# A change to a kernel

A Trainium2 kernel in raw Bass. Each change is traced through the code before it is run; then its result is given, and at the end why.

## The inputs

The reference program's inputs, by name, type and shape:

~~~text
x: float32 [3125, 64]
src: int32 [103125]
dst: int32 [103125]
edge_attr_64: float32 [103125, 64]
L0_gnn_enc_node_w: float32 [64, 64]
L0_gnn_enc_node_b: float32 [64]
L0_gnn_enc_edge_w: float32 [64, 64]
L0_gnn_enc_edge_b: float32 [64]
L0_gnn_ln_g: float32 [4, 64]
L0_gnn_ln_b: float32 [4, 64]
L0_gnn_mlp1_w: float32 [4, 64, 128]
L0_gnn_mlp1_b: float32 [4, 128]
L0_gnn_mlp_ln_g: float32 [4, 128]
L0_gnn_mlp_ln_b: float32 [4, 128]
L0_gnn_mlp2_w: float32 [4, 128, 64]
L0_gnn_mlp2_b: float32 [4, 64]
L0_gnn_t: float32 [4]
~~~

## The kernel

This version passes the check below. Parts that the changes do not touch are left out, as marked.

~~~python
import concourse.bass as bass
from concourse import mybir
from contextlib import ExitStack
P = 128
F = 64
HID = 128
LAYERS = 4
NODES = 3125
EDGES = 103125
NT = -(-NODES // P)
NP_ROWS = NT * P
HALVES = 2
CH = 1024
KT = CH // P
BANK = 512
SLOTS = 3
XS = 4
SQ = 32
NSQ = CH // SQ
FB = F // SQ
NSTORE = P // SQ
EA = -(-EDGES // HALVES)
EB = EDGES - EA
COLS = -(-EA // BANK) * BANK
NCH = -(-COLS // CH)
ROWS = P // HALVES
RC = COLS // ROWS
SKIP = (COLS - EA) // P
BOUNDARY_ROW = NCH * CH * HALVES
ZERO_ROW = BOUNDARY_ROW + 1
TABLE_ROWS = BOUNDARY_ROW + 2
EPS_MSG = 1e-7
LN_EPS = 1e-5
BIG = 1.5e38
FAR = 1 << 20
GROUPS = [(0, 4), (4, 4), (8, 4), (12, 4), (16, 4), (20, 3), (23, 2)]
NG = len(GROUPS)
TG = 4
H0_GROUPS = [(0, 7), (7, 7), (14, 7), (21, 4)]
KEY_SLOTS = 3
KEEP_CHUNKS = 2
KEEP_SLOTS = 2
NKEEP = -(-NCH // KEEP_CHUNKS)
GB = 5
PIECES_1H = NT // GB
SPLIT = 2
PARTS = [(0, SPLIT), (SPLIT, PIECES_1H)]
CHOSEN = [c for c in range(NCH) if c % 2 == 0 and 4 <= c <= 48]
NB1H = len(CHOSEN)
EARLY = NB1H
PART_SCALE = [2.0 ** 14, 2.0 ** 13, 2.0 ** 11, 2.0 ** 7, 2.0 ** -1]
BANK_COLS = HALVES * BANK
SUB = NB1H * BANK_COLS // P
assert ROWS * RC == COLS and sum(n for _, n in GROUPS) == NT and sum(n for _, n in H0_GROUPS) == NT
def width(c):
    return min(CH, COLS - c * CH)
def tiles(c):
    return width(c) // P
def first_tile(c):
    return SKIP if c == 0 else 0
def one_hot_bank(layer, c):
    n = CHOSEN.index(c) if c in CHOSEN else None
    return None if layer == 0 and n is not None and n >= EARLY else n
def built_in(layer, n):
    return layer == (0 if n < EARLY else 1)
def banks_before(layer, n):
    return n if layer == 0 else EARLY + (layer - 1) * NB1H + n
def loads_before(layer, n):
    return n if layer == 1 else EARLY + (layer - 2) * NB1H + n
def gathered_tiles(layer, c):
    return tiles(c) if one_hot_bank(layer, c) is None else BANK // P
def part_of(i):
    return 0 if i < SPLIT else 1
def keep_chunks(b):
    return range(b * KEEP_CHUNKS, min((b + 1) * KEEP_CHUNKS, NCH))
GATHERS_UP_TO = []
# ... lines 77 to 81 left out
def gnn_kernel(nc, x_nodes, x_t, dst_stream, src_tiles, src_banks, attr_t, enc_node_w, enc_node_b, enc_edge_w, enc_edge_b,
# ... lines 83 to 86 left out
    ALU, ACT, AX = mybir.AluOpType, mybir.ActivationFunctionType, mybir.AxisListType
# ... lines 88 to 92 left out
    with ExitStack() as ctx:
        def sb(name, shape, dt=f32):
            return ctx.enter_context(nc.sbuf_tensor(name, shape, dt))
        def slots(name, n, shape, dt=f32):
            return [sb(f"{name}{s}", shape, dt) for s in range(n)]
        def sem(name):
            return ctx.enter_context(nc.semaphore(name))
        def sems(name, n):
            return [sem(f"{name}{s}") for s in range(n)]
# ... lines 102 to 111 left out
        w2_mean = sb("w2_mean", [HID, LAYERS])
        b2_mean = sb("b2_mean", [P, LAYERS])
        g1c = sb("g1c", [HID, LAYERS])
        b1c = sb("b1c", [HID, LAYERS])
        lng = sb("lng", [P, LAYERS, F])
        lnb = sb("lnb", [P, LAYERS, F])
        tcol = sb("tcol", [P, LAYERS])
        keep8 = slots("keep", KEEP_SLOTS, [P, KEEP_CHUNKS * CH], u8)
        one_hot = sb("one_hot", [P, PIECES_1H, GB, BANK_COLS], fp8)
        z_parts = sb("z_parts", [P, NT, 3, F], bf16)
        scale_of = sb("scale_of", [P, NT])
        bit_words = sb("bit_words", [P, GB], i32)
        idx = sb("idx", [P, NCH * KT * HALVES], i32)
# ... lines 125 to 142 left out
        x_sb = sb("x_sb", [P, NT, F])
        z_sb = sb("z_sb", [P, NT, F])
        h_sb = sb("h_sb", [P, NT, F])
        agg = sb("agg", [P, NT, 2 * F])
        shared = sb("shared", [P, 4 * TG * HID + 4 * TG * F])
        def carve(at, n, inner):
            return shared[:, at:at + TG * inner * n].rearrange("p (s t e) -> p s t e", s=n, e=inner)
# ... lines 150 to 153 left out
        BW = BANK_COLS // 4
# ... lines 155 to 162 left out
        sq2 = slots("sq2", 2, [P, TG, F])
        sq3 = [attr[2][:, s * TG * F:(s + 1) * TG * F].rearrange("p (t f) -> p t f", f=F) for s in range(2)]
        zn = slots("zn", 2, [P, TG, F])
        yn = [attr[s][:, 0:TG * F].rearrange("p (t f) -> p t f", f=F) for s in range(2)]
        var1, sd1, rstd1 = (slots(n, 2, [P, TG]) for n in ("var1", "sd1", "rstd1"))
        var2, sd2, rstd2 = (slots(n, 2, [P, TG]) for n in ("var2", "sd2", "rstd2"))
        var3, sd3, rstd3, mean3 = (slots(n, 2, [P, TG]) for n in ("var3", "sd3", "rstd3", "mean3"))
# ... lines 170 to 201 left out
        X = [ctx.enter_context(nc.psum_tensor(f"X{s}", [P, CH], f32)) for s in range(XS)]
# ... lines 203 to 206 left out
        def ends_at(layer):
            return X[(layer + 1) * NCH % XS][0:1, :]
# ... lines 209 to 223 left out
        z_ready, z_stored = sem("z_ready"), sem("z_stored")
# ... lines 225 to 231 left out
        ends_ready, ends_stored = sem("ends_ready"), sem("ends_stored")
        agg_gathered = sems("agg_gathered", NG)
        nb_ready = sem("nb_ready")
        node_step, in_ready, in_t, in_copied = sem("node_step"), sem("in_ready"), sem("in_t"), sem("in_copied")
        hidden_ready, var1_ready, sd1_ready = sem("hidden_ready"), sem("var1_ready"), sem("sd1_ready")
        hid_ready, hid_t, hid_copied, conv_ready = sem("hid_ready"), sem("hid_t"), sem("hid_copied"), sem("conv_ready")
        h_added, h_sq, var2_ready, sd2_ready = sem("h_added"), sem("h_sq"), sem("var2_ready"), sem("sd2_ready")
        zn_ready, y_ready, y_sq, var3_ready, sd3_ready = sem("zn_ready"), sem("y_ready"), sem("y_sq"), sem("var3_ready"), sem("sd3_ready")
        fin_ready, out_stored = sem("fin_ready"), sem("out_stored")
        block = ctx.enter_context(nc.Block())
        N_X, N_DST, N_CONST, N_PARAM = 3, 6, 3, 7
        PREP_CHUNKS = range(1, 1 + NT)
        @block.sync
        def _(sp):
# ... lines 246 to 248 left out
            for h in range(HALVES):
                sp.dma_start(dnow[h * ROWS:(h + 1) * ROWS, :], dst_now[h]).then_inc(dst_landed, 16)
                sp.dma_start(dbef[h * ROWS:(h + 1) * ROWS, :], dst_before[h]).then_inc(dst_landed, 16)
                sp.dma_start(last_i[:, h:h + 1], dst_stream[h:h + 1, COLS:COLS + 1].broadcast_to([P, 1])).then_inc(dst_landed, 16)
            sp.dma_start(idx[:, :], src_tiles).then_inc(idx_landed, 16)
            sp.wait_ge(consts_set, 1)
# ... lines 255 to 257 left out
            def load_attr(g):
                if g >= SLOTS:
                    sp.wait_ge(attr_used, g - SLOTS + 1)
                c = g % NCH
                sp.dma_start(attr[g % SLOTS][:, 0:width(c)], attr_t[c * P:(c + 1) * P, 0:width(c)])\
                    .then_inc(attr_landed[g % SLOTS], 16)
            def load_keep(k):
                layer, b = k // NKEEP, k % NKEEP
                if k >= KEEP_SLOTS:
                    layer_was, b_was = (k - KEEP_SLOTS) // NKEEP, (k - KEEP_SLOTS) % NKEEP
                    sp.wait_ge(pen_ready, layer_was * NCH + keep_chunks(b_was)[-1] + 1)
                at = b * KEEP_CHUNKS * CH
                n = sum(width(c) for c in keep_chunks(b))
                for h in range(HALVES):
                    sp.dma_start(keep8[k % KEEP_SLOTS][h * F:(h + 1) * F, 0:n],
                                 keep_stream[h][:, at:at + n].broadcast_to([F, n])).then_inc(keep_landed[k % KEEP_SLOTS], 16)
            def load_bits(n):
                if n == 0:
                    sp.wait_ge(bits_stored, 16)
                    sp.wait_ge(z_split, 1)
                if n >= 2:
                    sp.wait_ge(built, (n - 1) * PIECES_1H)
                if n >= EARLY:
                    sp.wait_ge(z_split, 2)
                sp.dma_start(bits_now[n % 2].bitcast(u8).rearrange("p (r c) -> p r c", c=BANK_COLS),
                             bits_dram[:, n * BANK_COLS:(n + 1) * BANK_COLS].unsqueeze(0)
                             .broadcast_to([P, PIECES_1H + 1, BANK_COLS])).then_inc(bits_landed[n % 2], 16)
            def store_part(n, part):
                a, b = PARTS[part]
                sp.wait_ge(built, n * PIECES_1H + b)
                sp.dma_start(one_hot_dram[n * P:(n + 1) * P, a:b], one_hot[:, a:b]).then_inc(hot_stored[part], 16)
# ... lines 289 to 366 left out
        def _(pool):
            nc.gpsimd.memset(ident[:, :], 0.0).then_inc(ident_set, 1)
            pool.wait_ge(ident_set, 1)
            nc.gpsimd.affine_select(out=ident[:, :], in_=ident[:, :], compare_op=ALU.not_equal, fill=1.0, base=0,
                                    pattern=[[-1, P]], channel_multiplier=1).then_inc(ident_set, 1)
            nc.gpsimd.iota(node_i[:, :], pattern=[[P, NT]], base=0, channel_multiplier=1).then_inc(pool_set, 1)
            nc.gpsimd.memset(gath[0][:, 0:SKIP * HALVES * F], 0.0).then_inc(pool_set, 1)
            pool.wait_ge(pool_set, 2)
            pool.wait_ge(ident_set, 2)
            def settle():
                pool.sem_inc(settled, 1)
            def gather_keys(i):
                if i == 0:
                    pool.wait_ge(rows_found, 1)
                    pool.wait_ge(keys_stored, 16)
                if i >= KEY_SLOTS:
                    pool.wait_ge(keys_counted, i - KEY_SLOTS + 1)
                settle()
                pool.indirect_dma_start(out=key_rows[i % KEY_SLOTS], out_offset=None, in_=keys_dram,
                                        in_offset=bass.IndirectOffsetOnAxis(ap=row_i[:, i:i + 1], axis=0))\
                    .then_inc(keys_gathered[i % KEY_SLOTS], 16)
            for layer in range(LAYERS):
                if layer == 0:
                    pool.wait_ge(idx_landed, 16)
                    pool.wait_ge(z_stored, 16 * len(H0_GROUPS))
                else:
                    pool.wait_ge(z_stored, 16 * (len(H0_GROUPS) + layer * NG))
                for c in range(NCH):
                    g = layer * NCH + c
                    s = g % SLOTS
                    if g >= SLOTS:
                        pool.wait_ge(x_ready, g - SLOTS + 1)
                    settle()
                    for n in range(first_tile(c) * HALVES, gathered_tiles(layer, c) * HALVES):
                        col = c * KT * HALVES + n
                        pool.indirect_dma_start(out=gath[s][:, n * F:(n + 1) * F], out_offset=None, in_=z_table,
                                                in_offset=bass.IndirectOffsetOnAxis(ap=idx[:, col:col + 1], axis=0))\
                            .then_inc(gathered[s], 16)
                    if layer == 0 and c in PREP_CHUNKS:
                        gather_keys(c - PREP_CHUNKS[0])
                pool.wait_ge(stored[0], 16 * NSTORE * ((layer + 1) * NCH // 2 + ((layer + 1) * NCH) % 2))
                pool.wait_ge(stored[1], 16 * NSTORE * ((layer + 1) * NCH // 2))
                pool.wait_ge(ends_stored, 16 * (layer + 1))
                if layer == 0:
                    pool.wait_ge(zero_stored, 16)
                    pool.wait_ge(pos_ready, 1)
                settle()
                for i, (t0, n) in enumerate(GROUPS):
                    for t in range(t0, t0 + n):
                        pool.indirect_dma_start(out=agg[:, t, :], out_offset=None, in_=rows_table,
                                                in_offset=bass.IndirectOffsetOnAxis(ap=pos_i[:, t:t + 1], axis=0))\
                            .then_inc(agg_gathered[i], 16)
        @block.tensor
        def _(pe):
# ... lines 421 to 432 left out
            def edge_product(layer, c):
                g = layer * NCH + c
                s = g % SLOTS
                pe.wait_ge(attr_landed[s], 16 * (g // SLOTS + 1))
                if g >= XS:
                    pe.wait_ge(num_ready, g - XS + 1)
                for b in range(0, width(c), BANK):
                    last = nc.tensor.matmul(X[g % XS][:, b:b + BANK], enc_edge2[:, :], attr[s][:, b:b + BANK],
                                            start=True, stop=False)
                last.then_inc(attr_used, 1)
            def add_by_one_hot(layer, c, part):
                x = X[(layer * NCH + c) % XS]
# ... lines 445 to 449 left out
                for i in range(*PARTS[part]):
                    if built_in(layer, n):
                        pe.wait_ge(built, n * PIECES_1H + i + 1)
                    for k in range(GB):
                        for third in range(3):
                            for h in range(HALVES):
                                last = nc.tensor.matmul(x[h * F:(h + 1) * F, BANK:CH], z_parts[:, i * GB + k, third, :],
                                                        one_hot[:, i, k, h * BANK:(h + 1) * BANK], start=False,
                                                        stop=(i * GB + k == NT - 1 and third == 2))
                    last.then_inc(used, 1)
            def add_rows(layer, c):
                g = layer * NCH + c
                s = g % SLOTS
                pe.wait_ge(gathered[s], 16 * GATHERS_UP_TO[g])
                for k in range(gathered_tiles(layer, c)):
                    last = nc.tensor.matmul(X[g % XS][:, k * P:(k + 1) * P], gath[s][:, k * P:(k + 1) * P], ident[:, :],
                                            is_transpose=True, start=False, stop=((k + 1) * P % BANK == 0))
                last.then_inc(x_ready, 1)
            def turn_in(q, i, n):
                if q >= 2:
                    pe.wait_ge(in_copied, q - 1)
                for k in range(n):
                    nc.tensor.matmul(in_bank[q % 2][0:F, k * P:(k + 1) * P], z_sb[:, GROUPS[i][0] + k, :], ident[:, :],
                                     is_transpose=True, start=k == 0, stop=False)
                pe.wait_ge(in_ready, q + 1)
                for k in range(n):
                    last = nc.tensor.matmul(in_bank[q % 2][0:F, k * P:(k + 1) * P], node_in[q % 2][:, k, :], ident[:, :],
                                            is_transpose=True, start=False, stop=k == n - 1)
                last.then_inc(in_t, 1)
            def hidden(q, i, n, layer):
                pe.wait_ge(in_copied, q + 1)
                for k in range(n):
                    last = nc.tensor.matmul(hid_bank[q % 2][:, k * HID:(k + 1) * HID], inT[q % 2][:, k * P:(k + 1) * P],
                                            w1[:, layer, :], start=True, stop=True)
                last.then_inc(hidden_ready, 1)
            def turn_hid(q, i, n):
                pe.wait_ge(hid_ready, q + 1)
                for k in range(n):
                    last = nc.tensor.transpose(turn_bank[q % 2][:, k * P:(k + 1) * P], hid[q % 2][:, k, :], ident[:, :])
                last.then_inc(hid_t, 1)
            def convolve(q, i, n, layer):
                pe.wait_ge(hid_copied, q + 1)
                for k in range(n):
                    last = nc.tensor.matmul(conv_bank[q % 2][:, k * F:(k + 1) * F], hidT[q % 2][:, k * P:(k + 1) * P],
                                            w2[:, layer, :], start=True, stop=True)
                last.then_inc(conv_ready, 1)
            for layer in range(LAYERS):
                if layer > 0:
                    pe.wait_ge(h_added, layer * NG)
                edge_product(layer, 0)
                edge_product(layer, 1)
# ... lines 501 to 514 left out
                for n in range(2):
                    last = nc.tensor.matmul(ends_at(layer)[:, (n + 1) * P:(n + 2) * P], state[g % 2][:, n, w - 1:w], ident[:, :],
                                            start=True, stop=True)
                last.then_inc(ends_t, 1)
                pe.wait_ge(ends_ready, layer + 1)
                if layer == 0:
                    pe.wait_ge(weights_ready, 1)
                for i in range(NG + 1):
                    q = layer * NG + i
                    if i < NG:
                        turn_in(q, i, GROUPS[i][1])
                    if i >= 1:
                        turn_hid(q - 1, i - 1, GROUPS[i - 1][1])
                    if i < NG:
                        hidden(q, i, GROUPS[i][1], layer)
                    if i >= 1:
                        convolve(q - 1, i - 1, GROUPS[i - 1][1], layer)
        @block.scalar
        def _(act):
            def penalties(layer, c):
                g = layer * NCH + c
                s = g % SLOTS
                w = width(c)
                k, at = layer * NKEEP + c // KEEP_CHUNKS, c % KEEP_CHUNKS * CH
                act.wait_ge(keep_landed[k % KEEP_SLOTS], 16 * HALVES * (k // KEEP_SLOTS + 1))
                if g >= SLOTS:
                    act.wait_ge(num_ready, g - SLOTS + 1)
                nc.scalar.activation(decay[s][:, 0:w], keep8[k % KEEP_SLOTS][:, at:at + w], ACT.Copy,
                                     scale=BIG, bias=-BIG).then_inc(pen_ready, 1)
            def messages(layer, c):
                g = layer * NCH + c
                s = g % SLOTS
                w = width(c)
                act.wait_ge(x_ready, g + 1)
                if g >= SLOTS:
                    act.wait_ge(weighted, g - SLOTS + 1)
                nc.scalar.activation(msg[s][:, 0:w], X[g % XS][:, 0:w], ACT.Relu, bias=edge_bias[:, :]).then_inc(msg_ready, 1)
                act.wait_ge(msg_ready, g + 1)
                nc.scalar.activation(X[g % XS][:, 0:w], msg[s][:, 0:w], ACT.Copy, scale=tcol[:, layer:layer + 1])\
                    .then_inc(tm_ready, 1)
# ... lines 555 to 567 left out
            def load_part(layer, n, part):
                a, b = PARTS[part]
                act.wait_ge(used, (banks_before(layer, n) - 1) * PIECES_1H + b)
                if layer <= 2:
                    act.wait_ge(hot_stored[part], 16 * (EARLY if layer == 1 else NB1H))
                act.dma_start(one_hot[:, a:b].bitcast(f32), one_hot_dram[n * P:(n + 1) * P, a:b].bitcast(f32)).then_inc(hot_landed[part], 16)
            def denominators(layer, i):
                t, n = GROUPS[i]
                act.wait_ge(agg_gathered[i], 16 * n * (layer + 1))
                nc.scalar.activation(nb[(layer * NG + i) % 2][:, 0:n, :].rearrange("p t (f j) -> p t f j", f=FB),
                                     agg_parts[:, t:t + n, :, 0, :], ACT.Copy, bias=1e-16)\
                    .then_inc(nb_ready, 1)
            def copy_in(q, n):
                act.wait_ge(in_t, q + 1)
                nc.scalar.activation(inT[q % 2][0:F, 0:n * P], in_bank[q % 2][0:F, 0:n * P], ACT.Copy).then_inc(in_copied, 1)
            def square_hidden(q, n):
                act.wait_ge(hidden_ready, q + 1)
                for k in range(n):
                    last = nc.scalar.activation(sq1[q % 2][:, k, :], hid_bank[q % 2][:, k * HID:(k + 1) * HID], ACT.Square,
                                                accum_out=var1[q % 2][:, k:k + 1])
                last.then_inc(var1_ready, 1)
            def deviation(count, ready, var, sd, n, scale, done):
                act.wait_ge(ready, count)
                nc.scalar.activation(sd[:, 0:n], var[:, 0:n], ACT.Sqrt, bias=eps_col[:, :], scale=scale).then_inc(done, 1)
            def copy_hid(q, n, layer):
                act.wait_ge(hid_t, q + 1)
                nc.scalar.activation(hidT[q % 2][:, 0:n * P], turn_bank[q % 2][:, 0:n * P], ACT.Relu,
                                     bias=b1c[:, layer:layer + 1], scale=g1c[:, layer:layer + 1]).then_inc(hid_copied, 1)
            def square_h(q, t, n):
                act.wait_ge(h_added, q + 1)
                nc.scalar.activation(sq2[q % 2][:, 0:n, :], h_sb[:, t:t + n, :], ACT.Square).then_inc(h_sq, 1)
            def write_z(q, t, n):
                act.wait_ge(zn_ready, q + 1)
                nc.scalar.activation(z_sb[:, t:t + n, :], zn[q % 2][:, 0:n, :], ACT.Relu).then_inc(z_ready, 1)
            def square_y(i, n):
                act.wait_ge(y_ready, i + 1)
                nc.scalar.activation(sq3[i % 2][:, 0:n, :], yn[i % 2][:, 0:n, :], ACT.Square).then_inc(y_sq, 1)
            for i, (t, n) in enumerate(H0_GROUPS):
                act.wait_ge(h0_ready, i + 1)
                nc.scalar.activation(z_sb[:, t:t + n, :], h0_bank[i][:, 0:n * F].rearrange("p (t f) -> p t f", f=F), ACT.Copy)\
                    .then_inc(h0_copied, 1)
            act.wait_ge(consts_landed, 16 * N_CONST)
            act.wait_ge(consts_set, 5)
            for layer in range(LAYERS):
                for c in range(NCH):
                    if c == 0:
                        penalties(layer, 0)
                        if layer == 0:
                            act.wait_ge(t_landed, 16)
                    messages(layer, c)
                    exponents(layer, c)
                    if c < NCH - 1:
                        penalties(layer, c + 1)
                    if layer > 0:
                        for part in range(len(PARTS)):
                            n = -1 if c == 0 else one_hot_bank(layer, c + 2 - part)
                            if n is not None and n + 1 < NB1H and not built_in(layer, n + 1):
                                load_part(layer, n + 1, part)
                act.wait_ge(ends_shifted, layer + 1)
                nc.scalar.activation(ends_exp[:, :], ends_shift[:, :], ACT.Exp).then_inc(ends_exped, 1)
                g, c = layer * NCH + NCH - 1, NCH - 1
                act.wait_ge(rows_ready, g + 1)
                n = NSQ if layer == 0 else width(c) // SQ
                for a in range(NSTORE // 2, NSTORE):
# ... lines 632 to 634 left out
                if layer == 0:
                    act.wait_ge(params_landed, 16 * N_PARAM)
                denominators(layer, 0)
                for i in range(NG + 3):
                    q = layer * NG + i
                    if 1 <= i <= NG:
                        deviation(q, var1_ready, var1[(q - 1) % 2], sd1[(q - 1) % 2], GROUPS[i - 1][1], 1.0 / HID, sd1_ready)
                    if i < NG:
                        copy_in(q, GROUPS[i][1])
                    if 2 <= i <= NG + 1:
                        square_h(q - 2, *GROUPS[i - 2])
                    if 1 <= i <= NG:
                        copy_hid(q - 1, GROUPS[i - 1][1], layer)
                    if 2 <= i <= NG + 1:
                        deviation(q - 1, var2_ready, var2[(q - 2) % 2], sd2[(q - 2) % 2], GROUPS[i - 2][1], 1.0 / F, sd2_ready)
                    if i + 1 < NG:
                        denominators(layer, i + 1)
                    if layer < LAYERS - 1:
                        if 2 <= i <= NG + 1:
                            write_z(q - 2, *GROUPS[i - 2])
                    elif i >= 3:
                        square_y(i - 3, GROUPS[i - 3][1])
                        deviation(i - 2, var3_ready, var3[(i - 3) % 2], sd3[(i - 3) % 2], GROUPS[i - 3][1], 1.0 / F, sd3_ready)
                    if i < NG:
                        square_hidden(q, GROUPS[i][1])
        @block.vector
        def _(dve):
            v = nc.vector
            class Steps:
                def __init__(self, s, n=0):
                    self.s, self.n = s, n
                def mark(self, ins):
                    self.n += 1
                    ins.then_inc(self.s, 1)
                def wait(self):
                    dve.wait_ge(self.s, self.n)
                def link(self, ins):
                    self.mark(ins)
                    self.wait()
            v.memset(enc_edge2[:, :], 0.0).then_inc(consts_set, 1)
            v.memset(ones[:, :], 1.0).then_inc(consts_set, 1)
# ... lines 676 to 713 left out
            def turn_state(layer, c, q, done):
                g = layer * NCH + c
                w = width(c)
                v.transpose(rows[g % 2][:, 0:w // SQ, q, :], state[g % 2][:, q, 0:w].rearrange("p (b j) -> p b j", j=SQ))\
                    .then_inc(done, 1)
# ... lines 719 to 764 left out
            def softmax_sums(layer, c):
                if c == NCH - 1:
                    numerator_sums(layer, c - 1)
                running_max(layer, c)
                if c == NCH - 1:
                    ends_maxima(layer)
                if 0 < c < NCH - 1:
                    numerator_sums(layer, c - 1)
                denominator_sums(layer, c)
                if c == NCH - 1:
                    numerator_sums(layer, c)
            def split_z(layer):
                if layer == 0:
                    dve.wait_ge(h0_copied, len(H0_GROUPS))
                    dve.wait_ge(prep, p.n)
                else:
                    dve.wait_ge(z_ready, layer * NG)
                d = Steps(split_steps, layer * 4)
                d.link(v.tensor_tensor(z_rest, z_sb[:, :, :], scale_of[:, :].unsqueeze(2).broadcast_to([P, NT, F]), ALU.mult))
                d.link(v.tensor_copy(z_parts[:, :, 0, :], z_rest))
                d.link(v.tensor_tensor(z_rest, z_rest, z_parts[:, :, 0, :], ALU.subtract))
                d.link(v.tensor_copy(z_parts[:, :, 1, :], z_rest))
                v.tensor_tensor(z_parts[:, :, 2, :], z_rest, z_parts[:, :, 1, :], ALU.subtract).then_inc(z_split, 1)
            def find_bits():
                dve.wait_ge(banks_landed, 16)
                d = Steps(bits_steps)
                d.mark(v.tensor_single_scalar(lane_i32, src_i, P - 1, ALU.bitwise_and))
                d.link(v.tensor_single_scalar(blk_i, src_i, P.bit_length() - 1, ALU.arith_shift_right))
                d.mark(v.tensor_copy(bits[:, PIECES_1H, :], lane_i32))
                d.link(v.tensor_copy(blk, blk_i))
                d.link(v.tensor_scalar(five, blk, float(GB), None, ALU.is_ge))
                for i in range(2, PIECES_1H):
                    d.link(v.scalar_tensor_tensor(out=five, in0=blk, scalar=float(i * GB), in1=five, op0=ALU.is_ge, op1=ALU.add))
                d.link(v.scalar_tensor_tensor(out=blk, in0=five, scalar=float(-GB), in1=blk, op0=ALU.mult, op1=ALU.add))
                d.link(v.memset(power, 4.0))
                for k in range(1, GB):
                    d.link(v.tensor_scalar(factor, blk, float(k), 1.0, ALU.is_ge, ALU.add))
                    d.link(v.tensor_tensor(power, power, factor, ALU.mult))
                for i in range(PIECES_1H):
                    ins = v.scalar_tensor_tensor(out=bits[:, i, :], in0=five, scalar=float(i), in1=power,
                                                 op0=ALU.is_equal, op1=ALU.mult)
                    if i < PIECES_1H - 1:
                        d.link(ins)
                    else:
                        ins.then_inc(bits_ready, 1)
            def build_masks(n):
                dve.wait_ge(bits_landed[n % 2], 16 * (n // 2 + 1))
                d = Steps(build_steps, 2 * n)
                d.link(v.tensor_scalar(lane_mask.bitcast(u8), lane_bytes[n % 2], node_f[:, 0:1], 255.0, ALU.is_equal, ALU.mult))
                d.link(v.tensor_tensor(lane_bits.rearrange("p (k c) -> p k c", k=GB),
                                       lane_mask.bitcast(i32).unsqueeze(1).broadcast_to([P, GB, BW]),
                                       bit_words[:, :].unsqueeze(2).broadcast_to([P, GB, BW]), ALU.bitwise_and))
            def build_part(layer, n, part):
                a, b = PARTS[part]
                if n > 0:
                    dve.wait_ge(used, (banks_before(layer, n) - 1) * PIECES_1H + b)
                    dve.wait_ge(hot_stored[part], 16 * n)
                for i in range(a, b):
                    v.tensor_tensor(one_hot[:, i].rearrange("p k c -> p (k c)").bitcast(i32).rearrange("p (k c) -> p k c", k=GB),
                                    lane_bits.rearrange("p (k c) -> p k c", k=GB),
                                    bits_words[n % 2][:, i * BW:(i + 1) * BW].unsqueeze(1).broadcast_to([P, GB, BW]), ALU.bitwise_and)\
                        .then_inc(built, 1)
            def count_keys(i):
                dve.wait_ge(keys_gathered[i % KEY_SLOTS], 16 * (i // KEY_SLOTS + 1))
                if i > 0:
                    dve.wait_ge(keys_counted, i)
                v.tensor_scalar(junk[:, :], key_rows[i % KEY_SLOTS], query[:, i:i + 1], None, ALU.is_le, ALU.add,
                                accum_out=cnt_le[:, i:i + 1]).then_inc(counted_le, 1)
                dve.wait_ge(counted_le, i + 1)
                v.tensor_scalar(junk[:, :], key_rows[i % KEY_SLOTS], query[:, i:i + 1], None, ALU.is_equal, ALU.add,
                                accum_out=cnt_eq[:, i:i + 1]).then_inc(keys_counted, 1)
            def find_positions():
                dve.wait_ge(keys_counted, NT)
# ... lines 838 to 853 left out
            def centre_weights():
                dve.wait_ge(params_landed, 16 * N_PARAM)
                m = Steps(centred)
                m.mark(v.tensor_reduce(out=w1_mean[:, :], in_=w1[:, :, :], op=ALU.add, axis=AX.X))
                m.mark(v.tensor_reduce(out=w2_mean[:, :], in_=w2[:, :, :], op=ALU.add, axis=AX.X))
                m.link(v.tensor_reduce(out=b2_mean[:, :], in_=b2[:, :, :], op=ALU.add, axis=AX.X))
                m.mark(v.tensor_scalar(w1_mean[:, :], w1_mean[:, :], 1.0 / HID, None, ALU.mult))
                m.mark(v.tensor_scalar(w2_mean[:, :], w2_mean[:, :], 1.0 / F, None, ALU.mult))
                m.link(v.tensor_scalar(b2_mean[:, :], b2_mean[:, :], 1.0 / F, None, ALU.mult))
                m.mark(v.tensor_tensor(w1[:, :, :], w1[:, :, :], w1_mean[:, :].unsqueeze(2).broadcast_to([F + 1, LAYERS, HID]),
                                       ALU.subtract))
                m.mark(v.tensor_tensor(w2[:, :, :], w2[:, :, :], w2_mean[:, :].unsqueeze(2).broadcast_to([HID, LAYERS, F]),
                                       ALU.subtract))
# ... lines 867 to 870 left out
            def ends_maxima(layer):
                at = ends_at(layer)
                dve.wait_ge(ends_t, 2 * layer + 1)
                ns.mark(v.tensor_copy(ends[:, 0:F], at[:, 0:F]))
                ns.link(v.tensor_scalar(ends[:, F:P], at[:, F:P], pen_same[0:1, :], None, ALU.add))
                ns.link(v.tensor_tensor(ends_max[:, :], ends[:, 0:F], ends[:, F:P], ALU.max))
                ns.mark(v.tensor_tensor(ends_shift[:, 0:F], ends[:, 0:F], ends_max[:, :], ALU.subtract))
                v.tensor_tensor(ends_shift[:, F:P], ends[:, F:P], ends_max[:, :], ALU.subtract).then_inc(ends_shifted, 1)
            def merge_ends(layer):
                at = ends_at(layer)
                dve.wait_ge(ends_t, 2 * layer + 2)
                dve.wait_ge(ends_exped, layer + 1)
                ns.mark(v.tensor_tensor(ends_w[:, 0, :], at[:, P:2 * P], ends_exp[:, :], ALU.mult))
                ns.link(v.tensor_tensor(ends_w[:, 1, :], at[:, 2 * P:3 * P], ends_exp[:, :], ALU.mult))
                v.tensor_tensor(ends_row[:, :, :, :].rearrange("o f q j -> o q f j"),
                                ends_w[:, :, 0:F].rearrange("o q (f j) -> o q f j", f=FB),
                                ends_w[:, :, F:P].rearrange("o q (f j) -> o q f j", f=FB), ALU.add).then_inc(ends_ready, 1)
            def root(count, ready, sd, rstd, n):
                dve.wait_ge(ready, count)
                ns.link(v.reciprocal(rstd[:, 0:n], sd[:, 0:n]))
            def scaled(dst, src, rstd, n, size):
                return v.tensor_tensor(dst, src, rstd[:, 0:n].unsqueeze(2).broadcast_to([P, n, size]), ALU.mult)
            def nodes(layer):
                final = layer == LAYERS - 1
                for i in range(NG + 4 if final else NG + 2):
                    q = layer * NG + i
                    if i < NG:
                        t, n = GROUPS[i]
                        s = q % 2
                        dve.wait_ge(nb_ready, q + 1)
                        dve.wait_ge(agg_gathered[i], 16 * n * (layer + 1))
                        ns.mark(v.reciprocal(nb[s][:, 0:n, :], nb[s][:, 0:n, :]))
                        inverted = ns.n
                    if 1 <= i <= NG:
                        m, r = GROUPS[i - 1][1], (q - 1) % 2
                    if i < NG:
                        dve.wait_ge(node_step, inverted)
                        v.tensor_tensor(node_in[s][:, 0:n, :].rearrange("p t (f j) -> p t f j", f=FB), agg_parts[:, t:t + n, :, 1, :],
                                        nb[s][:, 0:n, :].rearrange("p t (f j) -> p t f j", f=FB), ALU.mult).then_inc(in_ready, 1)
                    if 1 <= i <= NG:
                        root(q, sd1_ready, sd1[r], rstd1[r], m)
                        scaled(hid[r][:, 0:m, :], hid_bank[r][:, 0:m * HID].rearrange("p (k e) -> p k e", k=m), rstd1[r], m, HID)\
                            .then_inc(hid_ready, 1)
                    if 2 <= i <= NG + 1:
                        (t2, n2), s2 = GROUPS[i - 2], (q - 2) % 2
                        dve.wait_ge(conv_ready, q - 1)
                        v.tensor_tensor(h_sb[:, t2:t2 + n2, :], h_sb[:, t2:t2 + n2, :],
                                        conv_bank[s2][:, 0:n2 * F].rearrange("p (t f) -> p t f", f=F), ALU.add).then_inc(h_added, 1)
                    if 2 <= i <= NG + 1:
                        dve.wait_ge(h_sq, q - 1)
                        v.tensor_reduce(out=var2[s2][:, 0:n2], in_=sq2[s2][:, 0:n2, :], op=ALU.add, axis=AX.X)\
                            .then_inc(var2_ready, 1)
                    if final and i >= 3 and i - 3 < NG:
                        n3, s3 = GROUPS[i - 3][1], (i - 3) % 2
                        dve.wait_ge(y_sq, i - 2)
                        v.tensor_reduce(out=var3[s3][:, 0:n3], in_=sq3[s3][:, 0:n3, :], op=ALU.add, axis=AX.X)\
                            .then_inc(var3_ready, 1)
                    if 2 <= i <= NG + 1:
                        root(q - 1, sd2_ready, sd2[s2], rstd2[s2], n2)
                        z = zn[s2][:, 0:n2, :]
                        ns.link(scaled(z, h_sb[:, t2:t2 + n2, :], rstd2[s2], n2, F))
                        ns.link(v.tensor_tensor(z, z, lng[:, layer:layer + 1, :].broadcast_to([P, n2, F]), ALU.mult))
                        last = v.tensor_tensor(z, z, lnb[:, layer:layer + 1, :].broadcast_to([P, n2, F]), ALU.add)
                        if not final:
                            last.then_inc(zn_ready, 1)
                        else:
                            ns.link(last)
                            y, s4 = yn[(i - 2) % 2][:, 0:n2, :], (i - 2) % 2
                            if i == 2:
                                dve.wait_ge(nodes_landed, 16)
                            ns.link(v.scalar_tensor_tensor(out=z, in0=z, scalar=0.0, in1=x_sb[:, t2:t2 + n2, :],
                                                           op0=ALU.max, op1=ALU.add))
                            ns.link(v.tensor_reduce(out=mean3[s4][:, 0:n2], in_=z, op=ALU.add, axis=AX.X))
                            ns.link(v.tensor_scalar(mean3[s4][:, 0:n2], mean3[s4][:, 0:n2], 1.0 / F, None, ALU.mult))
                            v.tensor_tensor(y, z, mean3[s4][:, 0:n2].unsqueeze(2).broadcast_to([P, n2, F]), ALU.subtract)\
                                .then_inc(y_ready, 1)
                    if final and i >= 3 and i - 3 < NG:
                        (t3, n3), s3 = GROUPS[i - 3], (i - 3) % 2
                        root(i - 2, sd3_ready, sd3[s3], rstd3[s3], n3)
                        dve.wait_ge(y_ready, i - 2)
                        scaled(x_sb[:, t3:t3 + n3, :], yn[s3][:, 0:n3, :], rstd3[s3], n3, F).then_inc(fin_ready, 1)
            find_bits()
            dve.wait_ge(bits_stored, 16)
            p.link(v.memset(state[1][:, :, width(NCH - 1) - 1:width(NCH - 1)], 0.0))
            for layer in range(LAYERS):
                split_z(layer)
                for c in range(NCH):
# ... lines 958 to 971 left out
                    elif c == 0:
                        dve.wait_ge(h_added, layer * NG)
                        ns.link(v.tensor_tensor(h_sb[:, :, :], h_sb[:, :, :], b2[:, layer:layer + 1, :].broadcast_to([P, NT, F]),
                                                ALU.add))
                merge_ends(layer)
                nodes(layer)
def kernel(x, src, dst, edge_attr_64, L0_gnn_enc_node_w, L0_gnn_enc_node_b, L0_gnn_enc_edge_w, L0_gnn_enc_edge_b,
# ... lines 979 to 983 left out
    def arr(a):
        return np.asarray(a)
# ... lines 986 to 988 left out
    def streams(a, front):
        s = np.zeros((HALVES, front + COLS) + a.shape[1:], a.dtype)
        s[0, front + COLS - EA:] = a[:EA]
        s[1, front + COLS - EB:] = a[EA:][::-1]
        return s
    def chunked(a):
        s = np.zeros((HALVES, NCH * CH) + a.shape[2:], a.dtype)
        s[:, :COLS] = a
        return s.reshape((HALVES, NCH) + ((CH,) if a.ndim > 2 else (KT, P)) + a.shape[2:])
# ... lines 998 to 1028 left out
    args = [nc.dram_tensor(k, a.shape, mybir.dt.from_np(a.dtype), kind="ExternalInput").ap() for k, a in arrays.items()]
    f32 = mybir.dt.float32
    args.append(nc.dram_tensor("z_table", (NP_ROWS, F), f32).ap())
    args.append(nc.dram_tensor("rows_table", (TABLE_ROWS, 2 * F), f32).ap())
    args.append(nc.dram_tensor("keep_dram", (HALVES, COLS), mybir.dt.uint8).ap())
    args.append(nc.dram_tensor("keys_dram", (P, RC), f32).ap())
    args.append(nc.dram_tensor("bits_dram", (PIECES_1H + 1, NB1H * BANK_COLS), mybir.dt.uint8).ap())
    args.append(nc.dram_tensor("one_hot_dram", (NB1H * P, PIECES_1H, GB, BANK_COLS), mybir.dt.float8e5).ap())
    args.append(nc.dram_tensor("y_out", (NODES, F), f32, kind="ExternalOutput").ap())
# ... lines 1038 to 1041 left out
~~~

## The check

Each version is built for the chip and then run in the instruction-level simulator with its race detector on. The run must end, and the outputs must be finite and agree with the reference within bounds. A version can fail by a data race, a semaphore race, a deadlock, NaN or inf, wrong values, a read of memory that it has not written, or a refusal by the build. The simulator fills memory that was never written with NaN and refuses most reads of bytes that still belong to an earlier tile. The race detector takes semaphore waits and drains, with what follows from them, as order. Queue order serves between TensorE's matmuls and transposes, except in the row-tile case below; on another engine it does not order a compute instruction's write after an earlier compute instruction's read, whatever the distance. It also counts as data races, when nothing orders them, two engines on one PSUM bank and 32-partition quadrant, reads included; two matmuls from different row tiles of one tiling mode into one bank and quadrant; and two Pool instructions in which different Q7 cores both read or both write the same 16 partitions, the cores being counted from each operand's start partition. A wait on an engine's compute instruction covers its earlier compute instructions. Most reads of SBUF or PSUM bytes last written under another tensor's name are refused, padding included.

## Change 1, to the kernel above

~~~diff
--- before.py
+++ after.py
@@ -33,7 +33,7 @@
 LN_EPS = 1e-5
 BIG = 1.5e38
 FAR = 1 << 20
-GROUPS = [(0, 4), (4, 4), (8, 4), (12, 4), (16, 4), (20, 3), (23, 2)]
+GROUPS = [(0, 3), (3, 4), (7, 4), (11, 4), (15, 4), (19, 4), (23, 2)]
 NG = len(GROUPS)
 TG = 4
 H0_GROUPS = [(0, 7), (7, 7), (14, 7), (21, 4)]
@@ -115,6 +115,7 @@
         b1c = sb("b1c", [HID, LAYERS])
         lng = sb("lng", [P, LAYERS, F])
         lnb = sb("lnb", [P, LAYERS, F])
+        lnb_minus = sb("lnb_minus", [P, LAYERS, F])
         tcol = sb("tcol", [P, LAYERS])
         keep8 = slots("keep", KEEP_SLOTS, [P, KEEP_CHUNKS * CH], u8)
         one_hot = sb("one_hot", [P, PIECES_1H, GB, BANK_COLS], fp8)
@@ -235,8 +236,8 @@
         node_step, in_ready, in_t, in_copied = sem("node_step"), sem("in_ready"), sem("in_t"), sem("in_copied")
         hidden_ready, var1_ready, sd1_ready = sem("hidden_ready"), sem("var1_ready"), sem("sd1_ready")
         hid_ready, hid_t, hid_copied, conv_ready = sem("hid_ready"), sem("hid_t"), sem("hid_copied"), sem("conv_ready")
-        h_added, h_sq, var2_ready, sd2_ready = sem("h_added"), sem("h_sq"), sem("var2_ready"), sem("sd2_ready")
-        zn_ready, y_ready, y_sq, var3_ready, sd3_ready = sem("zn_ready"), sem("y_ready"), sem("y_sq"), sem("var3_ready"), sem("sd3_ready")
+        h_added, var2_ready, sd2_ready = sem("h_added"), sem("var2_ready"), sem("sd2_ready")
+        y_ready, var3_ready, sd3_ready, rstd3_ready = sem("y_ready"), sem("var3_ready"), sem("sd3_ready"), sem("rstd3_ready")
         fin_ready, out_stored = sem("fin_ready"), sem("out_stored")
         block = ctx.enter_context(nc.Block())
         N_X, N_DST, N_CONST, N_PARAM = 3, 6, 3, 7
@@ -465,12 +466,13 @@
                     last = nc.tensor.matmul(X[g % XS][:, k * P:(k + 1) * P], gath[s][:, k * P:(k + 1) * P], ident[:, :],
                                             is_transpose=True, start=False, stop=((k + 1) * P % BANK == 0))
                 last.then_inc(x_ready, 1)
-            def turn_in(q, i, n):
+            def turn_z(q, i, n):
                 if q >= 2:
                     pe.wait_ge(in_copied, q - 1)
                 for k in range(n):
                     nc.tensor.matmul(in_bank[q % 2][0:F, k * P:(k + 1) * P], z_sb[:, GROUPS[i][0] + k, :], ident[:, :],
                                      is_transpose=True, start=k == 0, stop=False)
+            def turn_in(q, n):
                 pe.wait_ge(in_ready, q + 1)
                 for k in range(n):
                     last = nc.tensor.matmul(in_bank[q % 2][0:F, k * P:(k + 1) * P], node_in[q % 2][:, k, :], ident[:, :],
@@ -519,10 +521,13 @@
                 pe.wait_ge(ends_ready, layer + 1)
                 if layer == 0:
                     pe.wait_ge(weights_ready, 1)
+                turn_z(layer * NG, 0, GROUPS[0][1])
                 for i in range(NG + 1):
                     q = layer * NG + i
+                    if i + 1 < NG:
+                        turn_z(q + 1, i + 1, GROUPS[i + 1][1])
                     if i < NG:
-                        turn_in(q, i, GROUPS[i][1])
+                        turn_in(q, GROUPS[i][1])
                     if i >= 1:
                         turn_hid(q - 1, i - 1, GROUPS[i - 1][1])
                     if i < NG:
@@ -593,15 +598,16 @@
                 act.wait_ge(hid_t, q + 1)
                 nc.scalar.activation(hidT[q % 2][:, 0:n * P], turn_bank[q % 2][:, 0:n * P], ACT.Relu,
                                      bias=b1c[:, layer:layer + 1], scale=g1c[:, layer:layer + 1]).then_inc(hid_copied, 1)
-            def square_h(q, t, n):
-                act.wait_ge(h_added, q + 1)
-                nc.scalar.activation(sq2[q % 2][:, 0:n, :], h_sb[:, t:t + n, :], ACT.Square).then_inc(h_sq, 1)
-            def write_z(q, t, n):
-                act.wait_ge(zn_ready, q + 1)
-                nc.scalar.activation(z_sb[:, t:t + n, :], zn[q % 2][:, 0:n, :], ACT.Relu).then_inc(z_ready, 1)
             def square_y(i, n):
                 act.wait_ge(y_ready, i + 1)
-                nc.scalar.activation(sq3[i % 2][:, 0:n, :], yn[i % 2][:, 0:n, :], ACT.Square).then_inc(y_sq, 1)
+                for k in range(n):
+                    last = nc.scalar.activation(sq3[i % 2][:, k, :], yn[i % 2][:, k, :], ACT.Square, accum_out=var3[i % 2][:, k:k + 1])
+                last.then_inc(var3_ready, 1)
+            def write_out(i, t, n):
+                act.wait_ge(rstd3_ready, i + 1)
+                for k in range(n):
+                    last = nc.scalar.activation(x_sb[:, t + k, :], yn[i % 2][:, k, :], ACT.Copy, scale=rstd3[i % 2][:, k:k + 1])
+                last.then_inc(fin_ready, 1)
             for i, (t, n) in enumerate(H0_GROUPS):
                 act.wait_ge(h0_ready, i + 1)
                 nc.scalar.activation(z_sb[:, t:t + n, :], h0_bank[i][:, 0:n * F].rearrange("p (t f) -> p t f", f=F), ACT.Copy)\
@@ -642,21 +648,18 @@
                     if i < NG:
                         copy_in(q, GROUPS[i][1])
                     if 2 <= i <= NG + 1:
-                        square_h(q - 2, *GROUPS[i - 2])
+                        deviation(q - 1, var2_ready, var2[(q - 2) % 2], sd2[(q - 2) % 2], GROUPS[i - 2][1], 1.0 / F, sd2_ready)
                     if 1 <= i <= NG:
                         copy_hid(q - 1, GROUPS[i - 1][1], layer)
-                    if 2 <= i <= NG + 1:
-                        deviation(q - 1, var2_ready, var2[(q - 2) % 2], sd2[(q - 2) % 2], GROUPS[i - 2][1], 1.0 / F, sd2_ready)
                     if i + 1 < NG:
                         denominators(layer, i + 1)
-                    if layer < LAYERS - 1:
-                        if 2 <= i <= NG + 1:
-                            write_z(q - 2, *GROUPS[i - 2])
-                    elif i >= 3:
+                    if layer == LAYERS - 1 and i >= 3:
                         square_y(i - 3, GROUPS[i - 3][1])
                         deviation(i - 2, var3_ready, var3[(i - 3) % 2], sd3[(i - 3) % 2], GROUPS[i - 3][1], 1.0 / F, sd3_ready)
                     if i < NG:
                         square_hidden(q, GROUPS[i][1])
+                    if layer == LAYERS - 1 and i >= 3:
+                        write_out(i - 3, *GROUPS[i - 3])
         @block.vector
         def _(dve):
             v = nc.vector
@@ -857,6 +860,7 @@
                 m.mark(v.tensor_reduce(out=w1_mean[:, :], in_=w1[:, :, :], op=ALU.add, axis=AX.X))
                 m.mark(v.tensor_reduce(out=w2_mean[:, :], in_=w2[:, :, :], op=ALU.add, axis=AX.X))
                 m.link(v.tensor_reduce(out=b2_mean[:, :], in_=b2[:, :, :], op=ALU.add, axis=AX.X))
+                m.mark(v.tensor_scalar(lnb_minus[:, :, :], lnb[:, :, :], -1.0, None, ALU.mult))
                 m.mark(v.tensor_scalar(w1_mean[:, :], w1_mean[:, :], 1.0 / HID, None, ALU.mult))
                 m.mark(v.tensor_scalar(w2_mean[:, :], w2_mean[:, :], 1.0 / F, None, ALU.mult))
                 m.link(v.tensor_scalar(b2_mean[:, :], b2_mean[:, :], 1.0 / F, None, ALU.mult))
@@ -892,7 +896,7 @@
                 return v.tensor_tensor(dst, src, rstd[:, 0:n].unsqueeze(2).broadcast_to([P, n, size]), ALU.mult)
             def nodes(layer):
                 final = layer == LAYERS - 1
-                for i in range(NG + 4 if final else NG + 2):
+                for i in range(NG + 3 if final else NG + 2):
                     q = layer * NG + i
                     if i < NG:
                         t, n = GROUPS[i]
@@ -917,38 +921,39 @@
                         v.tensor_tensor(h_sb[:, t2:t2 + n2, :], h_sb[:, t2:t2 + n2, :],
                                         conv_bank[s2][:, 0:n2 * F].rearrange("p (t f) -> p t f", f=F), ALU.add).then_inc(h_added, 1)
                     if 2 <= i <= NG + 1:
-                        dve.wait_ge(h_sq, q - 1)
-                        v.tensor_reduce(out=var2[s2][:, 0:n2], in_=sq2[s2][:, 0:n2, :], op=ALU.add, axis=AX.X)\
-                            .then_inc(var2_ready, 1)
+                        dve.wait_ge(h_added, q - 1)
+                        for k in range(n2):
+                            last = v.scalar_tensor_tensor(out=sq2[s2][:, k, :], in0=h_sb[:, t2 + k, :], scalar=1.0, in1=h_sb[:, t2 + k, :],
+                                                          op0=ALU.mult, op1=ALU.mult, accum_out=var2[s2][:, k:k + 1])
+                        last.then_inc(var2_ready, 1)
                     if final and i >= 3 and i - 3 < NG:
                         n3, s3 = GROUPS[i - 3][1], (i - 3) % 2
-                        dve.wait_ge(y_sq, i - 2)
-                        v.tensor_reduce(out=var3[s3][:, 0:n3], in_=sq3[s3][:, 0:n3, :], op=ALU.add, axis=AX.X)\
-                            .then_inc(var3_ready, 1)
+                        dve.wait_ge(sd3_ready, i - 2)
+                        v.reciprocal(rstd3[s3][:, 0:n3], sd3[s3][:, 0:n3]).then_inc(rstd3_ready, 1)
                     if 2 <= i <= NG + 1:
                         root(q - 1, sd2_ready, sd2[s2], rstd2[s2], n2)
                         z = zn[s2][:, 0:n2, :]
-                        ns.link(scaled(z, h_sb[:, t2:t2 + n2, :], rstd2[s2], n2, F))
-                        ns.link(v.tensor_tensor(z, z, lng[:, layer:layer + 1, :].broadcast_to([P, n2, F]), ALU.mult))
-                        last = v.tensor_tensor(z, z, lnb[:, layer:layer + 1, :].broadcast_to([P, n2, F]), ALU.add)
+                        for k in range(n2):
+                            ns.mark(v.scalar_tensor_tensor(out=zn[s2][:, k, :], in0=h_sb[:, t2 + k, :], scalar=rstd2[s2][:, k:k + 1],
+                                                           in1=lng[:, layer, :], op0=ALU.mult, op1=ALU.mult))
+                        ns.wait()
                         if not final:
-                            last.then_inc(zn_ready, 1)
+                            ns.link(v.tensor_tensor(z, z, lnb_minus[:, layer:layer + 1, :].broadcast_to([P, n2, F]), ALU.max))
+                            v.tensor_tensor(z_sb[:, t2:t2 + n2, :], z, lnb[:, layer:layer + 1, :].broadcast_to([P, n2, F]), ALU.add)\
+                                .then_inc(z_ready, 1)
                         else:
-                            ns.link(last)
-                            y, s4 = yn[(i - 2) % 2][:, 0:n2, :], (i - 2) % 2
+                            ns.link(v.tensor_tensor(z, z, lnb[:, layer:layer + 1, :].broadcast_to([P, n2, F]), ALU.add))
                             if i == 2:
                                 dve.wait_ge(nodes_landed, 16)
-                            ns.link(v.scalar_tensor_tensor(out=z, in0=z, scalar=0.0, in1=x_sb[:, t2:t2 + n2, :],
-                                                           op0=ALU.max, op1=ALU.add))
-                            ns.link(v.tensor_reduce(out=mean3[s4][:, 0:n2], in_=z, op=ALU.add, axis=AX.X))
-                            ns.link(v.tensor_scalar(mean3[s4][:, 0:n2], mean3[s4][:, 0:n2], 1.0 / F, None, ALU.mult))
-                            v.tensor_tensor(y, z, mean3[s4][:, 0:n2].unsqueeze(2).broadcast_to([P, n2, F]), ALU.subtract)\
+                            for k in range(n2):
+                                ns.mark(v.scalar_tensor_tensor(out=zn[s2][:, k, :], in0=zn[s2][:, k, :], scalar=0.0, in1=x_sb[:, t2 + k, :],
+                                                               op0=ALU.max, op1=ALU.add, accum_out=mean3[s2][:, k:k + 1]))
+                            ns.wait()
+                            ns.link(v.tensor_scalar(mean3[s2][:, 0:n2], mean3[s2][:, 0:n2], 1.0 / F, None, ALU.mult))
+                            if i >= 4:
+                                dve.wait_ge(fin_ready, i - 3)
+                            v.tensor_tensor(yn[s2][:, 0:n2, :], z, mean3[s2][:, 0:n2].unsqueeze(2).broadcast_to([P, n2, F]), ALU.subtract)\
                                 .then_inc(y_ready, 1)
-                    if final and i >= 3 and i - 3 < NG:
-                        (t3, n3), s3 = GROUPS[i - 3], (i - 3) % 2
-                        root(i - 2, sd3_ready, sd3[s3], rstd3[s3], n3)
-                        dve.wait_ge(y_ready, i - 2)
-                        scaled(x_sb[:, t3:t3 + n3, :], yn[s3][:, 0:n3, :], rstd3[s3], n3, F).then_inc(fin_ready, 1)
             find_bits()
             dve.wait_ge(bits_stored, 16)
             p.link(v.memset(state[1][:, :, width(NCH - 1) - 1:width(NCH - 1)], 0.0))
~~~

### Trace

1. Hunks in order.
 - GROUPS becomes 3,4,4,4,4,4,2.
 - A new SBUF tensor `lnb_minus` appears.
 - Semaphores `h_sq`, `zn_ready` and `y_sq` go, and `rstd3_ready` comes.
 - PE: `turn_in` splits into `turn_z` (z transposes, `in_bank`) and `turn_in`; `turn_z` runs one group ahead.
 - ACT: `square_h` and `write_z` go; `square_y` accumulates into `var3`; `write_out` writes `x_sb`; the `var2` deviation moves before `copy_hid`.
 - DVE: `centre_weights` fills `lnb_minus`; `nodes` squares h into `sq2`/`var2`, computes `rstd3`, writes `z_sb` and increments `z_ready`, and fuses `zn` and `mean3`.

2. GROUPS: 3+5·4+2 = 25 = NT, the starts 0,3,7,11,15,19,23 are contiguous, and the largest n is 4 = TG. Pool increments `agg_gathered[i]` by 16 per tile, and the waits use `16 * n * (layer + 1)` with the same n. NG stays 7. The store code on SP is left out, so its use of GROUPS is not visible.

3. `turn_z` slots. Does `turn_z(q+1)` overwrite a bank not yet copied? It waits `in_copied >= q`, which `copy_in(q-1)` supplies, and q-1 is the previous user of slot (q+1)%2. For q=0, `turn_z(0)` and `turn_z(1)` skip the wait and take slots 0 and 1. For q=3, `turn_z(4)` waits 3, from group 2. At i=6 none is issued. In layer 1, `turn_z(7)` waits 6 and `turn_z(8)` waits 7, both already reached. PE's `hidden(q-1)` waited for `in_copied >= q` anyway, so this adds no stall.

4. Accumulation left open. `turn_z(q+1)` uses `start=k == 0`, then `turn_in(q)` accumulates in the other slot. A group fills up to 4·128 = 512 fp32 columns, one whole bank, so two slots cannot share one. By the Trainium skill's PSUM page, `first_mm` clears only that bank's bits on the written quadrants; the q group's bits survive. Between `turn_z(q+1)` and `turn_in(q+1)` PE writes `turn_bank`, `hid_bank` and `conv_bank`. Their definitions are left out, but X fills all eight banks and four double-buffered users need exactly eight.

5. Bank conflict at the start of a layer: both `in_bank` slots are written right after `pe.wait_ge(ends_ready, layer + 1)`. DVE increments that at the end of `merge_ends`, after its softmax work, and `merge_ends` waits `ends_exped`, which follows ACT's earlier X accesses. Both engines have finished with X. Within a layer, `copy_in(q)` waits `in_t`, whose increment follows `turn_z(q+1)` on PE, so the two do not overlap.

6. `z_sb` hazards. Could DVE write a group that PE has yet to read? DVE waits `conv_ready, q - 1` before group i-2, and `convolve` follows that group's `turn_z` on PE. The next layer's reads come after `ends_ready`, which DVE raises after its `z_sb` writes. The earlier DMA stores from `z_sb` finished before Pool passed `z_stored`, and DVE waits `agg_gathered` behind that. `split_z` waits `z_ready >= layer*NG`, 7 increments per non-final layer, now all from DVE.

7. Removed ACT waits: did `z_ready` from ACT also protect `shared`, which `split_z` may reuse for `z_rest` (carving left out)? `square_hidden` raises `var1_ready`, ACT's deviation raises `sd1_ready`, and DVE's `root(q, ...)` waits on it for all seven groups. PE's reads of `hid` and `node_in` precede `conv_ready`, also waited on. The protection survives without `write_z`.

8. ACT order, deadlock question. At i, ACT now waits `var2_ready >= q-1` before `copy_hid(q-1)`. DVE reaches that through `in_ready`, `sd1_ready >= q` (ACT's first step at i) and `conv_ready >= q-1`. The last comes from `convolve(q-2)` in PE iteration i-1, using `copy_hid(q-2)` from ACT iteration i-1. None of these needs `copy_hid(q-1)`. At i=2 it is `convolve` of group 0, and at i=8 of group 6. There is no cycle.

9. Final layer loops. DVE at i waits `sd3_ready >= i-2`; ACT gives it at i after `square_y(i-3)`, whose `y_ready >= i-2` was raised by DVE at i-1. ACT passes `copy_hid(q-1)` because `hid_ready` q precedes this wait on DVE. `write_out(i-3)` then waits `rstd3_ready >= i-2`, raised by that reciprocal. At i>=4 DVE waits `fin_ready >= i-3`, from `write_out(i-4)` in ACT iteration i-1. First trip i=4: value 1, group 0. Last y at i=8: value 5, group 4. Both loops end at i=9 with group 6, so `range(NG + 3)` is enough.

10. Slot reuse there. `yn` of group j follows `fin_ready >= j-1`, that is `write_out(j-2)`, which also covers `square_y(j-2)`. `rstd3` of group 6 at i=9 replaces group 4's, released by `fin_ready >= 5` at i=8. `sd3`, `var3` and `sq3` of group j are written after `y_ready >= j+1`, which is behind DVE's reciprocal of j-2. `x_sb` is read by DVE before `y_ready`, and ACT writes it only after `rstd3_ready`.

11. DVE same-engine order. `h_added >= q-1` makes the sum visible before the squares. `root` links `rstd2`; the `zn` loop marks and then `ns.wait()`; the in-place `zn` loop with `mean3` also waits before `tensor_scalar`. Reuse of `zn`, `sq2`, `mean3` and `rstd2` two trips later lies behind later `ns` waits. `var2` is reused after `sd2_ready` was waited on, and `sd2` is rewritten only behind a later `var2_ready`.

12. Values. max(z, -b) + b equals max(z+b, 0). `var2` is meant to be the sum of squares with scale 1/F as before, and `mean3` the sum of max(z,0)+x. Would `accum_out` with `op1=ALU.mult` sum or multiply? The Trainium skill speaks of an accumulator output without naming the fold for this instruction; no printed line settles it. A sum is the plain reading.

13. `lnb_minus`: `centre_weights` waits `params_landed` for all N_PARAM loads, marks the write, and the later `m.link` on `b2_mean` covers it. Its call site is in left-out lines; PE's `weights_ready` wait places it before `nodes(0)` produces any z. It adds 1 KiB per partition; the total cannot be formed. ACT's Copy with a per-partition `scale` pointer has the same operand form as `tcol`, and all operands start at partition 0.

14. Weighing: no printed line leaves an unordered pair or a wait cycle. The riskiest new access is the early `turn_z` write into `in_bank`, closed by `pe.wait_ge(in_copied, q - 1)` and by `ends_ready` at the layer start. The remaining doubt is the fold of the accumulator in step 12, which would give wrong values. The forecast is a pass.

Verdict before the run: it passes the check (chance of passing: 79 in 100).

### Result

The version failed with a data race.

~~~text
RaceCondition: Single-core race (core 0)
WRITE(attr0) without proper synchronization with prior op READ(attr0) which is Activation instruction #1803, but this WRITE is only synchronized with Activation instructions through #1798.
Prior Instruction I-31404 : ACT Activation wait:S[rstd3_ready]>=1 out=[dt.float32@x_sb_set:[[1600, 128], [1, 64]]] in=[dt.float32@attr0_set:[[1024, 128], [1, 64]], 0, dt.float32@rstd30_set:[[4, 128], [1, 1]], 0] func=ActivationFunctionType.Copy 
Current Instruction I-37536 : DVE TensorTensor wait:S[node_step]>=213 out=[dt.float32@attr0_set:[[1024, 128], [1, 256]]] in=[dt.float32@zn0_set:[[256, 128], [1, 256]], dt.float32@mean30_set:[[4, 128], [1, 4], [0, 64]]] op=AluOpType.subtract  update:S[y_ready]++1
~~~

## Trying a fix

The message's DVE subtract writes 256 columns of `attr0`, which is `yn[0]`, from `zn0` and `mean30`. The ACT read is #1803, the first Copy of `write_out(0)`. In the last layer q = 21 + i, so `s2` = (q-2)%2 is 1 at i=2 and 0 at i=3. The change replaced `yn[(i - 2) % 2]` by `yn[s2]`: group 0 goes into `yn[1]`, group 1 into `yn[0]`, while ACT reads group j from `yn[j % 2]`. At i=3 no `fin_ready` wait applies. DVE has ACT only through `sd3_ready`, #1798; four `square_hidden` squares lie before #1803. ACT also squares the wrong slot. The repair must restore the shared parity; a wait alone would leave wrong data. `zn[s2]` and `mean3[s2]` stay inside DVE with one parity, and `rstd3[s3]` matches ACT.

~~~diff
--- before.py
+++ after.py
@@ -953,5 +953,5 @@
                             if i >= 4:
                                 dve.wait_ge(fin_ready, i - 3)
-                            v.tensor_tensor(yn[s2][:, 0:n2, :], z, mean3[s2][:, 0:n2].unsqueeze(2).broadcast_to([P, n2, F]), ALU.subtract)\
+                            v.tensor_tensor(yn[(i - 2) % 2][:, 0:n2, :], z, mean3[s2][:, 0:n2].unsqueeze(2).broadcast_to([P, n2, F]), ALU.subtract)\
                                 .then_inc(y_ready, 1)
             find_bits()
~~~

Group j is now written to `yn[j % 2]`, where `square_y(j)` and `write_out(j)` read it. At i=3 DVE writes `yn[1]`, which ACT has not read yet; at i=4 it writes `yn[0]` behind `fin_ready >= 1`, and so on to group 6. No space or count changes. What remains is whatever the first fault hid: the fold of `accum_out` and the left-out output store. Both are likely sound, so a pass is expected. Chance of passing: 88 in 100.

The patched version passed the check.

The pass bears out the slot mismatch, and the patch cures it: DVE's write again lands in the slot that ACT reads (the patched version was not run on a chip). It adds no wait and gives up no part of the change. The pass also clears the two doubts of the forecast, the fold of `accum_out` and the left-out output store, as far as this check tests them. Indexing `yn` in `square_y` and `write_out` by the parity of `layer * NG` plus the group's number (`q - 2` in DVE's loop, `q - 3` in ACT's) would be another place to mend; no run tested it.

## Why change 1 failed

The rule that decides the case is the check's: an access on ACT and one on DVE are ordered by semaphore waits and drains, with what follows from them, and a wait on an engine's compute instruction covers that instruction and its earlier compute instructions, not later ones. Before the change, `yn[(i - 2) % 2]` chose the slot of y, the same parity as ACT's.

A chip would be harmed: by the code, `square_y(0)` reads its slot before any final-layer y is in it, so statistics and outputs come from the wrong bytes even without the race (not run on a chip).

The trace in hindsight. Step 10 went wrong: "`yn` of group j follows `fin_ready >= j-1`, that is `write_out(j-2)`". The count itself holds from j = 2, but as an argument about slot reuse it assumed that group j's write takes slot j % 2, as ACT's reads do, and never evaluated `s2` in the final layer. Step 9 ran the semaphore values for i=4 and i=8 but no slot numbers.

The printed lines showed it: NG is 7, the last layer is 3, and the diff deletes `y, s4 = yn[(i - 2) % 2][:, 0:n2, :], (i - 2) % 2` from the same block and writes `yn[s2]` instead. Writing out the slots for i=2 alone would have shown the mismatch.

Step 14's "no printed line leaves an unordered pair" falls with it.

To carry over. When a change replaces one double-buffer index by another, evaluate both on the writer and on the reader in the layer concerned: an odd `layer * NG` makes `(q - 2) % 2` and `(i - 2) % 2` opposite, so semaphore counts that look right guard the other slot.
